# A change to a kernel

A Trainium2 kernel in Tile for eight cores. Each change is traced through the code before it is run; then its result is given, and at the end why.

## The inputs

From the reference program:

~~~python
kernel_name = 'mk_adaln_d1_jaxref_r4_345ef3'
~~~

The reference program's inputs, by name, type and shape, before any split over the cores:

~~~text
L0_attn_x: bfloat16 [16, 512, 256]
L0_attn_w_qkv: bfloat16 [256, 768]
L0_attn_w_proj: bfloat16 [256, 256]
L0_attn_b_proj: bfloat16 [256]
L0_ffn_router_weight: bfloat16 [16, 256]
L0_ffn_router_bias: bfloat16 [16]
L0_ffn_w_gate: bfloat16 [16, 128, 256]
L0_ffn_w_up: bfloat16 [16, 128, 256]
L0_ffn_w_down: bfloat16 [16, 256, 128]
L0_c: bfloat16 [16, 256]
L0_wmod: bfloat16 [256, 1536]
~~~

## The kernel

This version passes the check below.

~~~python
from contextlib import ExitStack
import numpy as np
import concourse.tile as tile
from concourse import mybir
F32 = mybir.dt.float32
BF = mybir.dt.bfloat16
ALU = mybir.AluOpType
AF = mybir.ActivationFunctionType
SHARD = ("core_a", "core_b", "hbm")
GROUPS = [list(range(8))]
NB, S, D, H, E = 2, 512, 256, 16, 16
def input_shard_spec():
    return {
        "L0_attn_x": (SHARD, None, None),
        "L0_c": (SHARD, None),
        "L0_ffn_w_gate": (SHARD, None, None),
        "L0_ffn_w_up": (SHARD, None, None),
        "L0_ffn_w_down": (SHARD, None, None),
    }
def _trig():
    inv = (1.0 / np.float32(10000.0) ** (np.arange(0, 16, 2, dtype=np.float32) / np.float32(16))).astype(np.float32)
    ang = (np.arange(S, dtype=np.float32)[None, :] * inv[:, None]).astype(np.float32)
    c, s = np.cos(ang), np.sin(ang)
    return np.tile(np.concatenate([c, c, s, s], 0), (4, 1)).astype(np.float32)
def _fold():
    r = np.arange(128)
    return ((r[:, None] // 32 == r[None, :] // 32) & (r[:, None] % 16 == r[None, :] % 16)).astype(np.float32)
CHUNKS = [(0, 0), (0, 1), (1, 0), (1, 1)]
def kernel(tc, ins, outs):
    nc = tc.nc
    V, G, A, T = nc.vector, nc.gpsimd, nc.scalar, nc.tensor
    x_in, c_in = ins["L0_attn_x"], ins["L0_c"]
    out = outs[0]
    out_v = out[:, :, :].rearrange("(r b) (c t p) f -> b c t p r f", b=2, c=2, t=2, p=128)
    npbf = mybir.dt.np(BF)
    trig_d = nc.inline_tensor(_trig(), name="trig_tab")
    fold_d = nc.inline_tensor(_fold().astype(npbf), name="fold_tab")
    id_d = nc.inline_tensor(np.eye(128, dtype=np.float32), name="ident_tab")
    idb_d = nc.inline_tensor(np.eye(128).astype(npbf), name="identb_tab")
    with ExitStack() as ctx:
        cst = ctx.enter_context(tc.tile_pool(name="cst", bufs=1))
        wrk = ctx.enter_context(tc.tile_pool(name="wrk", bufs=2))
        ppool = ctx.enter_context(tc.tile_pool(name="ppool", bufs=1))
        early = ExitStack()
        erl = early.enter_context(tc.tile_pool(name="erl", bufs=1))
        dram = ctx.enter_context(tc.tile_pool(name="dram", bufs=1, space=tile.bass.MemoryType.DRAM))
        ps = ctx.enter_context(tc.psum_pool(name="ps", bufs=1))
        xt = [cst.tile([128, 4, D], BF, name=f"xt{b}") for b in range(NB)]
        ct = cst.tile([128, 2, 2], BF, name="ct")
        idf = cst.tile([128, 128], F32, name="idf")
        wmod = erl.tile([128, 2, 1536], BF, name="wmod")
        wqkv = erl.tile([128, 2, 768], BF, name="wqkv")
        trig = erl.tile([128, S], F32, name="trig")
        fold = cst.tile([128, 128], BF, name="fold")
        wmod_v = ins["L0_wmod"][:, :].rearrange("(k p) n -> p k n", p=128)
        wqkv_v = ins["L0_attn_w_qkv"][:, :].rearrange("(k p) n -> p k n", p=128)
        x0_v = x_in[0].rearrange("(t p) f -> p t f", p=128)
        for b in range(NB):
            A.dma_start(out=ct[:, :, b], in_=c_in[b].rearrange("(k p) -> p k", p=128))
        for t2 in range(2):
            nc.sync.dma_start(out=xt[0][:, 2 * t2:2 * t2 + 2], in_=x0_v[:, 2 * t2:2 * t2 + 2])
        A.dma_start(out=wmod[:, :, 0:512], in_=wmod_v[:, :, 0:512])
        nc.sync.dma_start(out=wqkv[:, :, 0:512], in_=wqkv_v[:, :, 0:512])
        idb = cst.tile([128, 128], BF, name="idb")
        nc.sync.dma_start(out=idb[:], in_=idb_d[:, :])
        A.dma_start(out=trig[:], in_=trig_d[:, :])
        nc.sync.dma_start(out=fold[:], in_=fold_d[:, :])
        nc.sync.dma_start(out=idf[:], in_=id_d[:, :])
        nc.sync.dma_start(out=xt[1][:], in_=x_in[1].rearrange("(t p) f -> p t f", p=128))
        nc.sync.dma_start(out=wmod[:, :, 512:1536], in_=wmod_v[:, :, 512:1536])
        nc.sync.dma_start(out=wqkv[:, :, 512:768], in_=wqkv_v[:, :, 512:768])
        wg = erl.tile([128, 2, D], BF, name="wg")
        nc.sync.dma_start(out=wg[:], in_=ins["L0_ffn_w_gate"][:, :, :].rearrange("e i h -> i e h"))
        wu = erl.tile([128, 2, D], BF, name="wu")
        nc.sync.dma_start(out=wu[:], in_=ins["L0_ffn_w_up"][:, :, :].rearrange("e i h -> i e h"))
        wd = erl.tile([128, 2, 2, 128], BF, name="wd")
        for j in range(2):
            nc.sync.dma_start(out=wd[:, j], in_=ins["L0_ffn_w_down"][j].rearrange("(k p) i -> p k i", p=128))
        wproj = cst.tile([128, 2, D], BF, name="wproj")
        nc.sync.dma_start(out=wproj[:], in_=ins["L0_attn_w_proj"][:, :].rearrange("(k p) n -> p k n", p=128))
        bproj = cst.tile([128, D], BF, name="bproj")
        nc.sync.dma_start(out=bproj[:], in_=ins["L0_attn_b_proj"][:].partition_broadcast(128))
        rw = cst.tile([16, D], BF, name="rw")
        nc.sync.dma_start(out=rw[:], in_=ins["L0_ffn_router_weight"][:, :])
        rbias = cst.tile([128, E], BF, name="rbias")
        nc.sync.dma_start(out=rbias[:], in_=ins["L0_ffn_router_bias"][:].partition_broadcast(128))
        wmine = cst.tile([128, 2, 6, 128], BF, name="wmine")
        wall = cst.tile([128, 8, 2, 6, 128], BF, name="wall")
        wall_f = wall[:].rearrange("p r j q i -> p r (j q i)")
        ev = {(b, c): [cst.tile([128, 8, D if c else 2 * D], BF, name=f"ev{b}{c}{t}") if b == 1 else
                       dram.tile([8, 128, 2 * D], BF, name=f"ev{b}{c}{t}") for t in range(1 + (b and c))] for b, c in CHUNKS}
        okall = cst.tile([128, 8, 16], F32, name="okall")
        mainx = ExitStack()
        cc = mainx.enter_context(tc.collective(replica_groups=GROUPS, sems=7,
                                             shared_outs=[wall_f, okall[:]] + [t[:] for bc in CHUNKS for t in ev[bc]]))
        wz = erl.tile([128, 512], BF, name="wz")
        V.memset(wz[:], 0.0)
        wps = ps.tile([128, 512], F32, tag="b7", name="wps")
        for i in range(20):
            T.matmul(wps[:], lhsT=wz[:, 0:128], rhs=wz[:], start=True, stop=True)
        mhalf = cst.tile([128, 4], F32, name="mhalf")
        G.memset(mhalf[:], -0.5)
        onesf = cst.tile([128, 128], F32, name="onesf")
        G.memset(onesf[:], 1.0)
        s64 = cst.tile([128, 128], BF, name="s64")
        G.memset(s64[:], 1.0 / 64)
        modT = cst.tile([128, 12, 2], F32, name="modT")
        def layernorm_stats(src4, n, nm):
            st = wrk.tile([128, n, 6], F32, tag=f"st{n}", name=f"st_{nm}")
            mv = wrk.tile([128, n, 2], F32, tag=f"mv{n}", name=f"mv_{nm}")
            rs = wrk.tile([128, n], F32, tag=f"rs{n}", name=f"rs_{nm}")
            for t in range(n):
                V.bn_stats(st[:, t], src4[:, t])
                V.bn_aggr(mv[:, t], st[:, t])
            V.tensor_scalar(rs[:], mv[:, :, 1], 1e-5, None, ALU.add)
            G.tensor_tensor(rs[:], rs[:], mhalf[:, :n], ALU.pow)
            return mv, rs
        parts = cst.tile([128, 2, 3, 2], BF, name="parts")
        def silu_parts():
            th = cst.tile([128, 4], F32, name="th")
            sc = cst.tile([128, 2, 2], F32, name="sc")
            r1 = cst.tile([128, 2, 2], F32, name="r1")
            ctf = ct[:, :, :].rearrange("p k b -> p (k b)")
            A.activation(th[:], ctf, AF.Tanh, scale=0.5)
            rot = rotated_weights()
            next(rot)
            V.tensor_scalar(th[:], th[:], 0.5, 0.5, ALU.mult, ALU.add)
            next(rot)
            V.tensor_mul(sc[:].rearrange("p k b -> p (k b)"), th[:], ctf)
            next(rot)
            V.tensor_copy(parts[:, :, 0], sc[:])
            next(rot)
            V.tensor_sub(r1[:], sc[:], parts[:, :, 0])
            next(rot)
            V.tensor_copy(parts[:, :, 1], r1[:])
            next(rot)
            V.tensor_sub(parts[:, :, 2], r1[:], parts[:, :, 1])
        def modulation(kinds):
            k0, n = kinds[0], len(kinds)
            box = []
            def pe():
                mps = etile([128, 2 * n, 3, 2], F32, f"mps{k0}")
                box.append(mps)
                for i in range(2 * n):
                    col = k0 * 256 + i * 128
                    for k in range(2):
                        T.matmul(mps[:, i].rearrange("p a b -> p (a b)"), lhsT=wmod[:, k, col:col + 128],
                                 rhs=parts[:, k].rearrange("p a b -> p (a b)"), start=k == 0, stop=k == 1)
            def ev():
                V.tensor_reduce(modT[:, 2 * k0:2 * k0 + 2 * n], box[0][:].rearrange("p i a b -> p i b a"),
                                mybir.AxisListType.X, ALU.add)
                for i in (1, 4):
                    if i in kinds:
                        V.tensor_scalar(modT[:, 2 * i:2 * i + 2], modT[:, 2 * i:2 * i + 2], 1.0, None, ALU.add)
                for i in (2, 5):
                    if i in kinds:
                        g = modT[:, 2 * i:2 * i + 2]
                        mag, sgn = (wrk.tile([128, 2, 2], F32, tag=f"{n}", name=f"{n}{i}") for n in ("mag", "sgn"))
                        V.tensor_scalar(sgn[:], g, 0.0, 0.5, ALU.is_ge, ALU.subtract)
                        V.scalar_tensor_tensor(mag[:], g, -1.0, g, ALU.mult, ALU.max)
                        V.tensor_scalar(mag[:], mag[:], 0.25, 2.0, ALU.max, ALU.mult)
                        V.tensor_mul(g, mag[:], sgn[:])
            return [(pe, ev)]
        wqk = erl.tile([128, 2, 32, 32], BF, name="wqk")
        wv4 = wqkv[:, :, 0:512].rearrange("p k (h d) -> p k h d", d=16)
        hT, QT, KT, VV = [], [], [], []
        etag, enum = [0], ["b4", "b5", "b6", "b7"]
        def etile(shape, dt, name):
            etag[0] = (etag[0] + 1) % len(enum)
            return ps.tile(shape, dt, tag=enum[etag[0]], name=name)
        def rotated_weights():
            for k in range(2):
                yield V.tensor_copy(wqk[:, k, :, 0:16], wv4[:, k])
                yield V.tensor_scalar(wqk[:, k, :, 16:24], wv4[:, k, :, 8:16], -1.0, None, ALU.mult)
                yield V.tensor_copy(wqk[:, k, :, 24:32], wv4[:, k, :, 0:8])
        def normed(b, mv, rs):
            hn = erl.tile([128, 4, D], BF, tag="hn", name=f"hn{b}")
            for t in range(4):
                V.tensor_scalar(hn[:, t], xt[b][:, t], mv[:, t, 0:1], rs[:, t:t + 1], ALU.subtract, ALU.mult)
            return hn
        def project_h(b, hn):
            ht = erl.tile([128, 2, S], BF, name=f"hT{b}")
            hT.append(ht)
            QT.append(cst.tile([128, 4, S], BF, name=f"QT{b}"))
            KT.append(cst.tile([128, 4, S], BF, name=f"KT{b}"))
            def unit(f):
                box = []
                def pe():
                    pt = etile([128, 4, 128], BF, f"pt{b}{f}")
                    box.append(pt)
                    for t in range(4):
                        T.transpose(pt[:, t], hn[:, t, f * 128:(f + 1) * 128], idb[:])
                def ev():
                    pt = box[0]
                    dst = ht[:, f].rearrange("p (t q) -> p t q", t=4)
                    if f == 0:
                        A.activation(dst, pt[:], AF.Identity, scale=modT[:, 2 + f, b:b + 1], bias=modT[:, f, b:b + 1])
                    else:
                        V.tensor_scalar(dst, pt[:], modT[:, 2 + f, b:b + 1], modT[:, f, b:b + 1], ALU.mult, ALU.add)
                return pe, ev
            return [unit(0), unit(1)]
        def project_qk(b):
            ht = hT[b]
            def proj(g, qk):
                box = []
                def pe():
                    p1 = etile([128, S], F32, f"pq{b}{g}{qk}")
                    box.append(p1)
                    hh = qk * 16 + g * 4
                    for k in range(2):
                        T.matmul(p1[:], lhsT=wqk[:, k, hh:hh + 4, :].rearrange("p h d -> p (h d)"),
                                 rhs=ht[:, k], start=k == 0, stop=k == 1)
                def ev():
                    if qk == 1:
                        V.tensor_mul(KT[b][:, g], box[0][:], trig[:])
                    else:
                        aq[g] = erl.tile([128, S], BF, tag="aq", name=f"aq{b}{g}", bufs=2)
                        V.tensor_mul(aq[g][:], box[0][:], trig[:])
                return pe, ev
            def fold_unit(g):
                box = []
                def pe():
                    p2 = etile([128, S], F32, f"pf{b}{g}")
                    box.append(p2)
                    T.matmul(p2[:], lhsT=fold[:], rhs=aq[g][:], start=True, stop=True)
                def ev():
                    A.copy(QT[b][:, g], box[0][:])
                return pe, ev
            aq = {}
            u = [proj(0, 0), proj(0, 1)]
            for g in range(4):
                if g < 3:
                    u += [proj(g + 1, 0)]
                u += [fold_unit(g)]
                if g < 3:
                    u += [proj(g + 1, 1)]
            return u
        def project_v(b):
            ht = hT[b]
            vt = cst.tile([128, 4, H, 17], BF, name=f"V{b}")
            G.memset(vt[:, :, :, 16:17], 1.0)
            VV.append(vt)
            def unit(t2):
                box = []
                def pe():
                    p1 = etile([128, 2, D], F32, f"pv{b}{t2}")
                    box.append(p1)
                    for t in range(2):
                        q0 = (t2 * 2 + t) * 128
                        for k in range(2):
                            T.matmul(p1[:, t], lhsT=ht[:, k, q0:q0 + 128], rhs=wqkv[:, k, 512:768],
                                     start=k == 0, stop=k == 1)
                def ev():
                    V.tensor_copy(vt[:, t2 * 2:t2 * 2 + 2, :, 0:16], box[0][:].rearrange("p t (h d) -> p t h d", d=16))
                return pe, ev
            return [unit(0), unit(1)]
        gaw, gbb, bgs = [], [], []
        x1 = [cst.tile([128, 4, D], F32, name=f"x1_{b}") for b in range(NB)]
        def gates(b):
            box, dgs = [], []
            def pre():
                for i, kind in enumerate((2, 5)):
                    for f in range(2):
                        dg = wrk.tile([128, 128], F32, tag="dg", name=f"dg{b}{i}{f}", bufs=4)
                        V.tensor_scalar(dg[:], idf[:], modT[:, 2 * kind + f, b:b + 1], None, ALU.mult)
                        dgs.append(dg)
            def pe():
                gp = etile([128, 2, D], F32, f"gp{b}")
                box.append(gp)
                for i in range(2):
                    for f in range(2):
                        T.matmul(gp[:, i, f * 128:(f + 1) * 128], lhsT=onesf[:], rhs=dgs[2 * i + f][:], start=True, stop=True)
            def ev():
                g2 = cst.tile([128, 2, D], F32, name=f"gate{b}")
                A.copy(g2[:], box[0][:])
                box.append(g2)
                gbb.append(g2)
            def ev2():
                g2 = box[1]
                wp = cst.tile([128, 2, D], BF, name=f"wp{b}")
                for k in range(2):
                    V.tensor_mul(wp[:, k], wproj[:, k], g2[:, 0])
                bg = wrk.tile([128, D], F32, tag="bg", name=f"bg{b}")
                V.tensor_mul(bg[:], bproj[:], g2[:, 0])
                bgc = cst.tile([128, D], BF, name=f"bgc{b}")
                G.tensor_copy(bgc[:], bg[:])
                G.tensor_sub(bg[64:128], bg[64:128], bgc[64:128])
                G.tensor_copy(bgc[64:128], bg[64:128])
                bgs.append(bgc)
                gaw.append(wp)
            return [(None, pre), (pe, ev), (None, ev2)]
        def weights():
            def unit(j, part):
                box = []
                def pe():
                    p1 = etile([128, 3, 128], BF, f"pw{j}{part}")
                    box.append(p1)
                    for n in range(3):
                        q = part * 3 + n
                        src = (wg[:, j, (q % 2) * 128:(q % 2 + 1) * 128] if q < 2 else
                               wu[:, j, (q % 2) * 128:(q % 2 + 1) * 128] if q < 4 else wd[:, j, q % 2])
                        T.transpose(p1[:, n], src, idb[:])
                def ev():
                    V.tensor_copy(wmine[:, j, part * 3:part * 3 + 3], box[0][:])
                return pe, ev
            def send():
                inc = cc.remote_dma_broadcast_einops(wall_f, wmine[:].rearrange("p j q i -> p (j q i)"),
                                                     remote_sem=cc.sems[0], repeat="R p f -> S p R f")
                cc.wait_inc(cc.sems[0], inc, acquire=[wall_f])
            return [unit(j, part) for j in range(2) for part in range(2)] + [(None, send)]
        rwT = cst.tile([128, 2, E], F32, name="rwT")
        rbias_f = cst.tile([128, E], F32, name="rbias_f")
        gs8 = cst.tile([128, 2, 8], F32, name="gs8")
        G.memset(gs8[:], -1e30)
        def router_weights():
            box = []
            def pe():
                p1 = etile([128, 2, E], BF, "prw")
                box.append(p1)
                for f in range(2):
                    T.transpose(p1[:, f], rw[:, f * 128:(f + 1) * 128], idb[0:16, 0:16])
            def ev():
                V.tensor_copy(rwT[:], box[0][:])
                V.tensor_copy(rbias_f[:], rbias[:])
            return [(pe, ev)]
        h2b, cbc, cb_dma, sgs, P, where = {}, {}, {}, {}, {}, {}
        recs = cst.tile([128, 8, H], F32, name="recs")
        flag = cst.tile([1, 1], mybir.dt.int32, name="flag")
        def check():
            rf = recs[:].rearrange("p t h -> p (t h)")
            cl = wrk.tile([128, 128], F32, tag="dg", name="chk_cl", bufs=4)
            okm = cst.tile([128, 1], F32, name="okm")
            V.tensor_scalar(cl[:], rf, 1e-15, 1e15, ALU.max, ALU.min)
            V.tensor_tensor(cl[:], cl[:], rf, ALU.is_equal)
            V.tensor_reduce(okm[:], cl[:], mybir.AxisListType.X, ALU.min)
            yield
            cp = ps.tile([128, 1], F32, tag="b4", name="chk_ps")
            T.matmul(cp[:], lhsT=onesf[:], rhs=okm[:], start=True, stop=True)
            yield
            okc = cst.tile([128, 16], F32, name="okc")
            V.tensor_copy(okc[:], cp[:].to_broadcast([128, 16]))
            yield
            inc = cc.remote_dma_broadcast_einops(okall[:], okc[:], remote_sem=cc.sems[6], repeat="R p f -> S p R f")
            cc.wait_inc(cc.sems[6], inc, acquire=[okall[:]])
            yield
        def settle():
            low = cst.tile([1, 1], F32, name="low")
            V.tensor_reduce(low[:], okall[0:1].rearrange("p r f -> p (r f)"), mybir.AxisListType.X, ALU.min)
            V.tensor_scalar(flag[:], low[:], 127.5, None, ALU.is_lt)
        def exact_probabilities(b, c):
            for g in range(4):
                for hp in range(2):
                    for n, bu in enumerate(bursts_of(c)):
                        used = bu[-1][3] + bu[-1][2]
                        P[b, c, 2 * g + hp, n] = ppool.tile([128, 2, used], BF, tag=f"P{c}", bufs=8 if c == 0 else 16,
                                                            name=f"Px{b}{c}{g}{hp}{n}")
                    for i in range(2):
                        r = 64 * hp + 32 * i
                        for tt in range(2):
                            qt = 2 * c + tt
                            w = (qt + 1) * 128
                            s = gu_tile("w0", [128, 512], F32)
                            T.matmul(s[:, :w], lhsT=QT[b][r:r + 32, g, qt * 128:w], rhs=KT[b][r:r + 32, g, :w],
                                     start=True, stop=True)
                            sf = mw.tile([128, 512], F32, tag="tn", name=f"sx{nc.get_next_instruction_name()}")
                            V.tensor_copy(sf[:, :w], s[:, :w])
                            G.affine_select(sf[:, w - 128:w], sf[:, w - 128:w], [[-1, 128]], ALU.is_ge, -1e30,
                                            base=0, channel_multiplier=1)
                            mxr = wrk.tile([128, 1], F32, tag="mxr", name=f"mx{nc.get_next_instruction_name()}")
                            V.tensor_reduce(mxr[:], sf[:, :w], mybir.AxisListType.X, ALU.max)
                            V.tensor_scalar(mxr[:], mxr[:], -0.25, None, ALU.mult)
                            pe = mw.tile([128, 512], BF, tag="a2", name=f"pe{nc.get_next_instruction_name()}", bufs=3)
                            A.activation(pe[:, :w], sf[:, :w], AF.Exp, scale=0.25, bias=mxr[:])
                            tp = gu_tile("w1", [128, 4, 128], BF)
                            for kt in range(qt + 1):
                                T.transpose(tp[:, kt], pe[:, kt * 128:(kt + 1) * 128], idb[:])
                                n, q0, off = where[c, kt]
                                d = off + qt * 128 - q0
                                V.tensor_copy(P[b, c, 2 * g + hp, n][:, i, d:d + 128], tp[:, kt])
        def gu_tile(tag, shape, dt):
            return pW.tile(shape, dt, tag=tag, name=f"x{nc.get_next_instruction_name()}")
        def bursts_of(c):
            if c == 0:
                return [[(0, 0, 256, 0), (1, 128, 128, 256)]]
            return [[(0, 256, 256, 0), (1, 256, 256, 256)], [(2, 256, 256, 0), (3, 384, 128, 256)]]
        for c in range(2):
            for n, bu in enumerate(bursts_of(c)):
                for kt, q0, nq, off in bu:
                    where[c, kt] = (n, q0, off)
        sturn = [0]
        def burst(b, c, g, hp, n, tag=None):
            bu = bursts_of(c)[n]
            used = bu[-1][3] + bu[-1][2]
            sturn[0] ^= 1
            s = pS.tile([128, 2, 512], F32, tag=tag or f"s{sturn[0]}", name=f"s{b}{c}{g}{hp}{n}")
            for kt, q0, nq, off in bu:
                for i in range(2):
                    r = 64 * hp + 32 * i
                    T.matmul(s[:, i, off:off + nq], lhsT=KT[b][r:r + 32, g, kt * 128:(kt + 1) * 128],
                             rhs=QT[b][r:r + 32, g, q0:q0 + nq], start=True, stop=True)
            def rest():
                p = ppool.tile([128, 2, used], BF, tag=f"P{c}", name=f"P{b}{c}{g}{hp}{n}", bufs=8 if c == 0 else 16)
                A.activation(p[:], s[:, :, :used], AF.Exp, scale=0.25)
                for kt, q0, nq, off in bu:
                    if kt >= 2 * c:
                        d = off + kt * 128 - q0
                        G.affine_select(p[:, :, d:d + 128], p[:, :, d:d + 128], [[0, 2], [1, 128]],
                                        ALU.is_ge, 0.0, base=0, channel_multiplier=-1)
                P[b, c, 2 * g + hp, n] = p
            return rest
        def bursts(b, c, tags):
            todo = [(g, hp, n) for g in range(4) for hp in range(2) for n in range(c + 1)]
            if len(tags) == 1:
                for k, t in enumerate(todo):
                    rest = burst(b, c, *t, tags[0])
                    yield
                    rest()
                    yield
                return
            rest = burst(b, c, *todo[0], tags[0])
            for k in range(len(todo)):
                after = burst(b, c, *todo[k + 1], tags[(k + 1) % 2]) if k + 1 < len(todo) else None
                yield
                rest()
                rest = after
                yield
        shared = {}
        def chain(b, c, tt, mt=None):
            if (b, c) not in shared:
                shared[b, c] = (wrk.tile([128, 2, 256], F32, tag="h2f", name=f"h2f{b}{c}"),
                                wrk.tile([128, 2, 256], BF, tag="h2b", name=f"h2b{b}{c}", bufs=4),
                                wrk.tile([128, 2, E], F32, tag="r_sg", name=f"r_sg{b}{c}"))
            hf, hb, sg = shared[b, c]
            h2b[b, c], sgs[b, c] = hb, sg
            qt = 2 * c + tt
            mt = mt or f"b{4 + tt}"
            pv = ps.tile([128, H, 17], F32, tag=mt, name=f"pv{b}{qt}")
            done = 0
            for h in range(H):
                g, i = divmod(h, 2)
                for kt in range(qt + 1):
                    n, q0, off = where[c, kt]
                    d = off + qt * 128 - q0
                    T.matmul(pv[:, h], lhsT=P[b, c, g, n][:, i, d:d + 128], rhs=VV[b][:, kt, h],
                             start=kt == 0, stop=kt == qt)
                done += qt + 1
                if done >= 10:
                    done = 0
                    yield
            yield
            rec = recs[:, 4 * b + qt]
            V.reciprocal(rec, pv[:, :, 16])
            o = wrk.tile([128, H, 16], BF, tag="o", name=f"o{b}{qt}")
            V.tensor_mul(o[:], pv[:, :, 0:16], rec.unsqueeze(2).to_broadcast([128, H, 16]))
            yield
            ot_ps = ps.tile([128, 2, 128], BF, tag=mt, name=f"otp{b}{qt}")
            of = o[:].rearrange("p h d -> p (h d)")
            for f in range(2):
                T.transpose(ot_ps[:, f], of[:, f * 128:(f + 1) * 128], idb[:])
            yield
            ot = wrk.tile([128, 2, 128], BF, tag="ot", name=f"ot{b}{qt}")
            V.tensor_copy(ot[:], ot_ps[:])
            yield
            pj = ps.tile([128, 1, D], F32, tag=mt, name=f"pj{b}{qt}")
            T.matmul(pj[:, 0], lhsT=idb[:], rhs=xt[b][:, qt], start=True, stop=False)
            T.matmul(pj[:, 0], lhsT=s64[:], rhs=bgs[b][:], start=False, stop=False)
            for f in range(2):
                T.matmul(pj[:, 0], lhsT=ot[:, f], rhs=gaw[b][:, f], start=False, stop=f == 1)
            yield
            nm = f"f{b}{qt}"
            st = wrk.tile([128, 1, 6], F32, tag="st1", name=f"st_{nm}")
            mv = wrk.tile([128, 2], F32, tag="mv1", name=f"mv_{nm}")
            rs = wrk.tile([128, 1], F32, tag="rs1", name=f"rs_{nm}")
            V.bn_stats(st[:, 0], pj[:, 0])
            V.bn_aggr(mv[:], st[:, 0])
            V.tensor_scalar(rs[:], mv[:, 1:2], 1e-5, None, ALU.add)
            yield
            G.tensor_tensor(rs[:], rs[:], mhalf[:, :1], ALU.pow)
            V.tensor_copy(x1[b][:, qt], pj[:, 0])
            yield
            h2n = wrk.tile([128, D], F32, tag="h2n", name=f"h2n{b}{qt}")
            V.tensor_scalar(h2n[:], pj[:, 0], mv[:, 0:1], rs[:, 0:1], ALU.subtract, ALU.mult)
            yield
            hp = ps.tile([128, 2, 128], F32, tag=mt, name=f"hp{b}{qt}")
            for f in range(2):
                T.transpose(hp[:, f], h2n[:, f * 128:(f + 1) * 128], idf[:])
            yield
            A.activation(hf[:, 0, tt * 128:(tt + 1) * 128], hp[:, 0], AF.Identity,
                         scale=modT[:, 8, b:b + 1], bias=modT[:, 6, b:b + 1])
            V.tensor_scalar(hf[:, 1, tt * 128:(tt + 1) * 128], hp[:, 1], modT[:, 9, b:b + 1], modT[:, 7, b:b + 1],
                            ALU.mult, ALU.add)
            yield
            lp = ps.tile([128, E], F32, tag=mt, name=f"lp{b}{qt}")
            for f in range(2):
                T.matmul(lp[:], lhsT=hf[:, f, tt * 128:(tt + 1) * 128], rhs=rwT[:, f], start=f == 0, stop=f == 1)
            G.tensor_copy(hb[:, :, tt * 128:(tt + 1) * 128], hf[:, :, tt * 128:(tt + 1) * 128])
            yield
            A.activation(sg[:, tt], lp[:], AF.Tanh, scale=0.5)
            yield
        def router(b, c):
            sg = sgs[b, c]
            def small(shape, nm, dt=F32):
                return wrk.tile(shape, dt, tag=f"r_{nm}", name=f"r_{nm}{b}{c}")
            V.tensor_scalar(sg[:], sg[:], 0.5, 0.5, ALU.mult, ALU.add)
            ss = small([128, 8, 4], "ss")
            V.tensor_add(ss[:].rearrange("p (t g) d -> p t (g d)", t=2), sg[:],
                         rbias_f[:].unsqueeze(1).to_broadcast([128, 2, E]))
            mx, s3 = small([128, 8, 2], "mx"), small([128, 8, 3], "s3")
            V.tensor_tensor(mx[:], ss[:, :, 0:2], ss[:, :, 2:4], ALU.max)
            V.tensor_add(s3[:, :, 0:2], ss[:, :, 0:2], ss[:, :, 2:4])
            V.tensor_add(s3[:, :, 2:3], mx[:, :, 0:1], mx[:, :, 1:2])
            yield
            V.tensor_reduce(gs8[:, :, 0:4], s3[:].rearrange("p (t g) d -> p t g d", t=2), mybir.AxisListType.X, ALU.max)
            g8, t8 = small([128, 2, 8], "g8"), small([128, 2, 8], "t8")
            pen, mk = small([128, 2, 4], "pen"), small([128, 2, E], "mk")
            wr, wsum = small([128, 2, E], "wr"), small([128, 2], "ws")
            for tt in range(2):
                V.max(g8[:, tt], gs8[:, tt])
            for tt in range(2):
                V.tensor_scalar(pen[:, tt], gs8[:, tt, 0:4], g8[:, tt, 1:2], -1e9, ALU.is_lt, ALU.mult)
            yield
            V.tensor_add(mk[:].rearrange("p t (g d) -> p (t g) d", d=4), ss[:],
                         pen[:].rearrange("p t g -> p (t g)").unsqueeze(2).to_broadcast([128, 8, 4]))
            for tt in range(2):
                V.max(t8[:, tt], mk[:, tt])
            for tt in range(2):
                V.scalar_tensor_tensor(wr[:, tt], mk[:, tt], t8[:, tt, 3:4], sg[:, tt], ALU.is_ge, ALU.mult,
                                       accum_out=wsum[:, tt:tt + 1])
            yield
            V.tensor_scalar(wsum[:], wsum[:], 1e-20, None, ALU.add)
            V.reciprocal(wsum[:], wsum[:])
            wb = small([128, 2, E], "wb", BF)
            for tt in range(2):
                V.tensor_scalar(wb[:, tt], wr[:, tt], wsum[:, tt:tt + 1], 2.5, ALU.mult, ALU.mult)
            cd = dram.tile([16, 256], BF, name=f"cd{b}{c}")
            for tt in range(2):
                nc.sync.dma_start(out=cd[:, tt * 128:(tt + 1) * 128].rearrange("e p -> p e"), in_=wb[:, tt])
            cb = mw.tile([128, E, 256], BF, tag="cb", name=f"cb{b}{c}", bufs=3)
            nc.sync.dma_start(out=cb[:].rearrange("p e q -> p (e q)"),
                              in_=cd[:].rearrange("e q -> (e q)").partition_broadcast(128))
            cbc[b, c] = cb
            yield
        cx = [cc]
        class Piece:
            def __init__(self, b, c, tiles, acc_tag):
                self.b, self.c, self.tiles, self.acc_tag = b, c, tiles, acc_tag
                self.q0, self.w = tiles[0] * 128, len(tiles) * 128
                self.nm = f"{b}{c}{tiles[0]}"
        class Group:
            def __init__(self, p, e, n, last=False):
                self.p, self.e, self.n, self.last, self.twice = p, e, n, last, False
            def m1(self, gp, up):
                self.half(0, gp)
                self.half(1, up)
            def half(self, q, dst):
                p, e, n, w = self.p, self.e, self.n, self.p.w
                if q:
                    self.up = dst
                else:
                    self.gp = dst
                if True:
                    for j in range(n):
                        for k in range(2):
                            T.matmul(dst[:, j * w:(j + 1) * w], lhsT=wall[:, (e + j) // 2, (e + j) % 2, q * 2 + k],
                                     rhs=h2b[p.b, p.c][:, k, p.q0:p.q0 + w], start=k == 0, stop=k == 1)
            def silu(self):
                self.m, self.id, self.a1 = self.n * self.p.w, f"{self.p.nm}{self.e}", None
                self.a1 = mw.tile([128, 512], BF, tag="si", name=f"si{self.id}", bufs=2)
                A.activation(self.a1[:, :self.m], self.gp, AF.Silu)
            def tanh(self):
                self.m, self.id, self.a1 = self.n * self.p.w, f"{self.p.nm}{self.e}", None
                self.tn = mw.tile([128, 512], F32, tag="tn", name=f"tn{self.id}")
                A.activation(self.tn[:, :self.m], self.gp, AF.Tanh, scale=0.5)
            def gate(self):
                self.gate1()
                self.gate2()
            def gate1(self):
                m = self.m
                if self.a1 is not None:
                    return
                self.twice = True
                self.a1 = mw.tile([128, 512], F32, tag="a1", name=f"a1{self.id}")
                V.scalar_tensor_tensor(self.a1[:, :m], self.tn[:, :m], 1.0, self.gp, ALU.add, ALU.mult)
            def gate2(self):
                m = self.m
                self.a2 = mw.tile([128, 512], BF, tag="a2", name=f"a2{self.id}", bufs=3)
                if self.twice:
                    V.scalar_tensor_tensor(self.a2[:, :m], self.a1[:, :m], 0.5, self.up, ALU.mult, ALU.mult)
                else:
                    V.tensor_mul(self.a2[:, :m], self.a1[:, :m], self.up)
            def route(self):
                p, m = self.p, self.m
                self.a3 = mw.tile([128, 512], BF, tag="a3", name=f"a3{self.id}", bufs=5)
                (V if self.last else G).tensor_mul(
                    self.a3[:, :m].rearrange("p (e q) -> p e q", q=p.w), self.a2[:, :m].rearrange("p (e q) -> p e q", q=p.w),
                    cbc[p.b, p.c][:, self.e:self.e + self.n, p.q0:p.q0 + p.w])
            def m3(self):
                p, e = self.p, self.e
                if e == 0:
                    p.acc = ps.tile([128, len(p.tiles), D], F32, tag=p.acc_tag, name=f"acc{p.nm}{nc.get_next_instruction_name()}")
                for j in range(self.n):
                    for i in range(len(p.tiles)):
                        T.matmul(p.acc[:, i], lhsT=self.a3[:, j * p.w + i * 128:j * p.w + (i + 1) * 128],
                                 rhs=wall[:, (e + j) // 2, (e + j) % 2, 4:6].rearrange("p a i -> p (a i)"),
                                 start=(e == 0 and j == 0 and i == 0), stop=(e + j == E - 1), skip_group_check=True)
                return e + self.n == E
        def result(p):
            nt, b, c = len(p.tiles), p.b, p.c
            yt = wrk.tile([128, nt, D], F32, tag=f"yt{nt}", name=f"yt{p.nm}", bufs=1)
            V.tensor_mul(yt[:], p.acc[:], gbb[b][:, 1:2].to_broadcast([128, nt, D]))
            p.mo = wrk.tile([128, nt, D], BF, tag=f"mo{nt}", name=f"mo{p.nm}", bufs=3 if nt == 2 else 2)
            t0 = 2 * c + p.tiles[0]
            V.tensor_add(p.mo[:], yt[:], x1[b][:, t0:t0 + nt])
        def send(p):
            nt, b, c = len(p.tiles), p.b, p.c
            piece = p.tiles[0] if nt == 1 else 0
            d, sem = ev[b, c][piece], cx[0].sems[1 + CHUNKS.index((b, c)) + piece]
            inc = cx[0].remote_dma_broadcast_einops(d[:], p.mo[:].rearrange("p t f -> p (t f)"), remote_sem=sem,
                                                    repeat="R p f -> S p R f" if b == 1 else "R p f -> S R p f")
            cx[0].wait_inc(sem, inc, acquire=[d[:]])
            for i, tt in enumerate(p.tiles):
                src = d[:, :, i * D:(i + 1) * D]
                nc.sync.dma_start(out=out_v[b, c, tt], in_=src if b == 1 else src.rearrange("r p f -> p r f"))
        def groups_of(p):
            n = 512 // p.w
            return [Group(p, e, n) for e in range(0, E, n)]
        def every(*gens):
            for g in gens:
                yield from g
        def units(todo):
            back = None
            for pe, evac in todo:
                if back:
                    back()
                if pe:
                    pe()
                back = evac
                yield
            back()
            yield
        def hold(gen):
            while mw is None:
                yield
            yield from gen
        active, mw = [], None
        def spawn(gen, delay=0, first=False):
            active.insert(0 if first else len(active), [delay, gen])
        def beats(n=None):
            while active and (n is None or n > 0):
                for it in list(active):
                    if it[0] > 0:
                        it[0] -= 1
                    else:
                        try:
                            next(it[1])
                        except StopIteration:
                            active.remove(it)
                if n is not None:
                    n -= 1
        with tc.manual_schedule(engines={mybir.EngineType.DVE}):
            st0 = layernorm_stats(xt[0], 4, "a0")
            silu_parts()
            hn0 = normed(0, *st0)
            for pe, evac in modulation([0, 1]) + project_h(0, hn0):
                pe()
                evac()
            st1 = layernorm_stats(xt[1], 4, "a1")
        psS = ExitStack()
        pS = psS.enter_context(tc.psum_pool(name="pS", bufs=1))
        def now(todo):
            for pe, evac in todo:
                if pe:
                    pe()
                evac()
        def drain(gen):
            for _ in gen:
                pass
        def scores(b, c, g):
            for hp in range(2):
                for n in range(c + 1):
                    burst(b, c, g, hp, n)()
        def project_and_score(b, c):
            u = project_qk(b)
            for g, order in enumerate(((0, 3, 1), (2, 6, 4), (5, 9, 7), (8, 11, 10))):
                now([u[i] for i in order])
                scores(0, c, g)
        project_and_score(0, 0)
        now(project_v(0) + modulation([2, 3, 4, 5]) + gates(0) + weights() + router_weights())
        enum[:] = ["b6", "b7"]
        now(project_h(1, normed(1, *st1)))
        project_and_score(1, 1)
        now(project_v(1) + gates(1))
        early.close()
        mw = ctx.enter_context(tc.tile_pool(name="mw", bufs=2, reuse_waits="tile"))
        with tc.high_priority(offset=110):
            for t in range(2):
                drain(chain(0, 0, t))
            drain(router(0, 0))
        for g in range(4):
            scores(1, 0, g)
        for t in range(2):
            drain(chain(0, 1, t))
        drain(router(0, 1))
        for g in range(4):
            scores(1, 1, g)
        pieces = [Piece(0, 0, [0, 1], "b7"), Piece(0, 1, [0, 1], "b6"), Piece(1, 0, [0, 1], "b7"),
                  Piece(1, 1, [0], "b6"), Piece(1, 1, [1], "b7")]
        todo = [g for p in pieces for g in groups_of(p)]
        for g in todo[-2:]:
            g.last = True
        inflight, closing, last = [], [], []
        def finish_pieces():
            if closing:
                p = closing.pop(0)
                result(p)
                send(p)
        def close(g):
            if g.m3():
                closing.append(g.p)
        psS.close()
        pW = ctx.enter_context(tc.psum_pool(name="pW", bufs=1, reuse_waits="tile"))
        turn, count = [0], [0]
        def gu(w, wide):
            count[0] += 1
            turn[0] = (turn[0] + 1) % (3 if wide else 2)
            pool, tag = ((pW, "w0"), (pW, "w2"), (ps, "b4"))[turn[0]]
            g, u = (pool.tile([128, 512], F32, tag=f"{tag[0]}{int(tag[1]) + i}", name=f"gu{count[0]}{i}") for i in range(2))
            return g[:], u[:]
        ET = mybir.EngineType
        manual = ExitStack()
        manual.enter_context(tc.manual_schedule(engines={ET.PE, ET.Activation, ET.DVE, ET.Pool}))
        spawn(every(chain(1, 0, 0), chain(1, 1, 0)))
        spawn(every(chain(1, 0, 1), router(1, 0), chain(1, 1, 1), router(1, 1), check()), 2)
        while todo:
            wide = not active
            if len(todo) == 5:
                settle()
            beats(1)
            g = todo.pop(0)
            gp, up = gu(g.p.w, wide)
            h = last.pop() if last else None
            g.half(0, gp)
            if h:
                h.gate1()
            beats(1)
            g.half(1, up)
            g.silu()
            if h:
                h.gate2()
                h.route()
                inflight.append(h)
            last.append(g)
            finish_pieces()
            while len(inflight) > 2:
                close(inflight.pop(0))
        h = last.pop()
        h.gate()
        h.route()
        for g in inflight + [h]:
            close(g)
            finish_pieces()
        manual.close()
        mainx.close()
        unsafe = nc.values_load(flag[0:1, 0:1], min_val=0, max_val=1)
        with tc.If(unsafe != 0):
            with tc.collective(replica_groups=GROUPS, sems=6, shared_outs=[t[:] for bc in CHUNKS for t in ev[bc]]) as again:
                cx[0] = again
                for b, c in CHUNKS:
                    exact_probabilities(b, c)
                    shared.pop((b, c))
                    for tt in range(2):
                        for _ in chain(b, c, tt):
                            pass
                    for _ in router(b, c):
                        pass
                    for piece in ([[0], [1]] if b and c else [[0, 1]]):
                        p = Piece(b, c, piece, "b6")
                        for g in groups_of(p):
                            g.m1(*gu(p.w, False))
                            g.silu()
                            g.gate()
                            g.route()
                            g.m3()
                        result(p)
                        send(p)
~~~

## The check

Each version is built for the chip and then run in the instruction-level simulator with its race detector on. The run must end, and the outputs must be finite and agree with the reference within bounds. A version can fail by a data race, a semaphore race, a deadlock, NaN or inf, wrong values, a read of memory that it has not written, or a refusal by the build. The simulator fills memory that was never written with NaN and refuses most reads of bytes that still belong to an earlier tile. Tile gives a tile its slot at its first write; tiles of one tag take their slots in the order in which the code first writes them, while other ready work may be reordered; a deadlock over slots is found when the kernel is built.

## Change 1, to the kernel above

~~~diff
--- before.py
+++ after.py
@@ -703,6 +703,9 @@
         drain(router(0, 1))
         for g in range(4):
             scores(1, 1, g)
+        for t in range(2):
+            drain(chain(1, 0, t))
+        drain(router(1, 0))
         pieces = [Piece(0, 0, [0, 1], "b7"), Piece(0, 1, [0, 1], "b6"), Piece(1, 0, [0, 1], "b7"),
                   Piece(1, 1, [0], "b6"), Piece(1, 1, [1], "b7")]
         todo = [g for p in pieces for g in groups_of(p)]
@@ -729,8 +732,8 @@
         ET = mybir.EngineType
         manual = ExitStack()
         manual.enter_context(tc.manual_schedule(engines={ET.PE, ET.Activation, ET.DVE, ET.Pool}))
-        spawn(every(chain(1, 0, 0), chain(1, 1, 0)))
-        spawn(every(chain(1, 0, 1), router(1, 0), chain(1, 1, 1), router(1, 1), check()), 2)
+        spawn(chain(1, 1, 0), 6)
+        spawn(every(chain(1, 1, 1), router(1, 1), check()), 8)
         while todo:
             wide = not active
             if len(todo) == 5:
~~~

### Trace

1. The diff, hunk by hunk.
- Hunk 1: after `scores(1, 1, g)`, `chain(1, 0, 0)`, `chain(1, 0, 1)` and `router(1, 0)` are drained before `psS.close()`, outside the manual schedule. They touch PSUM tags b4 and b5, P tag `P0`, wrk tags (`h2f`, `h2b`, `r_sg`, `o`, `ot`, `h2n`, `r_*`), `recs[:, 4:6]`, `cd10`, and `cb` (mw, bufs=3).
- Hunk 2: the spawns become `chain(1, 1, 0)` with delay 6, and `chain(1, 1, 1)`, `router(1, 1)`, `check()` with delay 8.

2. Are the inputs of `chain(1, 0, t)` written earlier in the code? `P[1, 0, g, n]` comes from `scores(1, 0, g)`, `VV[1]` from `project_v(1)`, and `gaw[1]`, `bgs[1]` from `gates(1)`. `rwT` and `modT` precede too. All are first written before the new lines, so this closes.

3. Slots of `P0`: bufs=8, and chunk (0,0) makes 8 tiles, then (1,0) 8 more after `chain(0, 0, t)`. `P1` has 16 slots: (0,1) makes 16, and (1,1) makes 16 after `chain(0, 1, t)`. The added chain reads the second eight `P0` tiles and allocates none.

4. Slots of `cb`: bufs=3, one per router. Order is (0,0), (0,1), (1,0), then (1,1). The fourth write needs release of `cb00`, whose readers are the `route()` calls of piece (0,0). Widths: w=256 gives n=2, so 8 groups per piece; w=128 gives n=4, so 4 groups. Total 8+8+8+4+4=32. In the manual part, is `cb11` first written on the queue after the last `route()` of piece 0? The `cb` write is a sync-queue DMA, and sync is not in the manual set. It waits for group 7's route, executed in iteration 8 by `h.route()`. Iteration i performs two beats, so beats 1..18 precede that route.

5. When does `router(1, 1)` reach its DMA? For qt=3, each head adds 4, so a yield follows every 3 heads: heads 2, 5, 8, 11, 14, giving 5, then one more. Later yields are after `o`, transpose, `ot`, `pj`, stats, `pow`, `h2n`, `hp`, `hf`, `lp`, `sg`: 11. That is 17 yields. With delay 8, the first `next` is at beat 9. The 17 yields fill beats 9–25; beat 26 ends the chain and runs router's first part; the `cd` and `cb` DMAs come at beat 29, iteration 15. Group 7's route was issued in iteration 9, so no engine queue waits backwards. This closes.

6. First use of `cb11`: pieces (1,1) begin at group 24; its route is in iteration 26 (beat 51 on). `h2b11` is read at group 24's `half`, beat 49; `hb` writes come by beat 24. Written earlier, in program order.

7. Shared `h2b`, bufs=4: four chunks fit. `h2f` and `r_sg` have bufs=2: (1,0) reuses (0,0)'s and (1,1) reuses (0,1)'s, whose readers were traced earlier. `gs8` is one tile, with routers in order on it. Closed.

8. PSUM b4/b5: chains (1,1) take b4 and b5. `gu` uses `b4`/`b5` as the third pair only when `wide`, that is `active` empty. `active` includes delayed generators, so delay 6 does not make it wide. `check()` uses b4 also, inside the active period. Accumulators b7 and b6 are distinct. At piece transitions, acc (1,0) on b7 waits for `result` of piece 0, issued beforehand; unchanged.

9. Does `settle()` follow `check()`? `len(todo) == 5` occurs at iteration 28, before beats 55 and 56. Router yields at beats 26, 27, 28, 29; beat 30 enters `check()`, which yields at 30–33 and ends at 34. `okall` is received by then in code order, and `recs` 0–7 are all written: (1,0) under `recs[:, 4:6]`, (1,1) at `recs[:, 6:8]`, with reciprocal of qt=3 at beat 15. `chain(1, 1, 0)` starts at beat 7, three heads per step set aside qt=2: adding 3, yield every 4 heads (12), so 4+1 yields; its reciprocal is at beat 12. Closed.

10. Does the earlier chain delay the pool `pW`? `psS.close()` frees pS tags s0 and s1 (2 banks each for [128,2,512] F32), reused by w0–w3. The burst tiles finish with Exp on Activation, and the chains do not touch them. Before the manual part, PE work of chain (1,0) is scheduled by Tile with waits on released tiles. `mw` tags other than `cb` are untouched. `chain(1,1)` needs `P1` from already issued scores.

11. Can the free-scheduled chain deadlock over b4/b5? Order on each tag is (0,0), (0,1), (1,0), then manual (1,1); each tile's readers are in its own chain and precede the next tile of that tag. `cb10` takes the third, unused slot, so no wait on the experts.

12. Emergency path: `shared.pop((b, c))` still finds all four keys, since chain (1,0) fills its key earlier. `P`, `h2b` and `cbc` are replaced there as before; `unsafe` depends on `okall`, unchanged.

13. Forecast: no fault found. The riskiest new access is the third `cb`, written before any expert group runs; `bufs=3` gives it its own slot, and the fourth arrives at beat 29, after the route of group 7. Values are the same arithmetic in another order, so the version should pass.

Verdict before the run: it passes the check (chance of passing: 86 in 100).

### Result

The version passed the check.

## Why change 1 passed

A near version read memory that it had not written, or went out of bounds:

~~~text
concourse.bass_interp.WorkerFailure: Worker process crashed during simulation: 2 (exit code 1), 4 (exit code 1), 5 (exit code 1), 6 (exit code 1), 7 (exit code 1), 8 (exit code 1)
Worker 2 raised RuntimeError: Attempt to read data for sbuf tensor r_sg11_1475 (id: 218) accessed memory that's potentially conflicting with
- r_sg01_959 (line 432, id: 149)
(The other workers' errors are in this exception's `raised`, and on stderr.)
~~~

From that version to this one:

~~~diff
--- before.py
+++ after.py
@@ -734,5 +734,5 @@
         manual.enter_context(tc.manual_schedule(engines={ET.PE, ET.Activation, ET.DVE, ET.Pool}))
         spawn(chain(1, 1, 0), 6)
-        spawn(every(chain(1, 1, 1), router(1, 1), check()), 2)
+        spawn(every(chain(1, 1, 1), router(1, 1), check()), 8)
         while todo:
             wide = not active
~~~

The place most easily broken is `sg` of chunk (1,1). Its two halves are written by separate chains through `A.activation(sg[:, tt], lp[:], AF.Tanh, scale=0.5)`, while `router(1, 1)` opens with `V.tensor_scalar(sg[:], sg[:], 0.5, 0.5, ...)` and reads both. Only the order in which the generators emit code puts writer before reader.

`chain(1, 1, 0)` has 5 + 11 = 16 yields. With delay 6 its first step is beat 7, so it writes `sg[:, 0]` at beat 22. `chain(1, 1, 1)` has 6 + 11 = 17 yields. With delay 8 it runs at beats 9–25, writes `sg[:, 1]` at 25, and the router reads at 26. Delay 8 in the second `spawn` keeps this right.

With delay 2, the near version starts that chain at beat 3 and reads at beat 20, two beats before `sg[:, 0]` exists. Tag `r_sg` has two slots, so `r_sg11` follows `r_sg01`; the unwritten half still held that tile's bytes, exactly the pair in the message.

The rule comes from the check: the simulator refuses most reads of bytes that still belong to an earlier tile, this one included. In the first kernel the delay was also 2, but `every` put `chain(1, 0, 1)` and `router(1, 0)` first: write at beat 29, read at 39.

On a chip. No chip run of this version is shown, and a pass in the simulator leaves that open.

The trace in hindsight. The forecast was right, but the deciding test was never made. Step 5 places the router at beat 26, yet no step computes the `sg[:, 0]` write at beat 22; step 9 stops `chain(1, 1, 0)` at its reciprocal. Step 7 closes `r_sg` on slot reuse alone, without asking whether both halves are written. Step 13 names `cb` as the riskiest access, where the near version's run shows `sg`.

Step 4's "executed in iteration 8" is the ninth trip in the numbering of steps 5 and 6; its 18 beats are right. Other recounted numbers hold: 32 groups, `cb11` at beat 29, `settle()` before beat 55. The pass settles, for the simulator, the doubts about slots, PSUM tags and deadlock.

To carry over. When start delays of interleaved generators change, compute for every tile filled in parts by different generators the beat of each part's write and of the first whole-tile read, not slot reuse alone.
